# A change to a kernel

A Trainium2 kernel in raw Bass. Each change is traced through the code before it is run; then its result is given, and at the end why.

## The inputs

From the reference program:

~~~python
kernel_name = 'mk_prb_d2_jaxref_r8_cd10b5'
~~~

The reference program's inputs, by name, type and shape:

~~~text
L0_attn_x: float32 [4, 512, 256]
L0_attn_w_qkv: float32 [768, 256]
L0_attn_w_proj: float32 [256, 256]
L0_attn_b_proj: float32 [256]
L0_ffn_gate_w: float32 [16, 256]
L0_ffn_w_gate: float32 [16, 176, 256]
L0_ffn_w_up: float32 [16, 176, 256]
L0_ffn_w_down: float32 [16, 256, 176]
L1_attn_W_in: float32 [512, 256]
L1_attn_b_in: float32 [512]
L1_attn_W_out: float32 [256, 512]
L1_attn_b_out: float32 [256]
L1_attn_gamma: float32 [512]
L1_attn_beta: float32 [512]
L1_ffn_gate_weight: float32 [8, 256]
L1_ffn_w_gate: float32 [8, 176, 256]
L1_ffn_w_up: float32 [8, 176, 256]
L1_ffn_w_down: float32 [8, 256, 176]
L1_ffn_sw_gate: float32 [352, 256]
L1_ffn_sw_up: float32 [352, 256]
L1_ffn_sw_down: float32 [256, 352]
~~~

## The kernel

This version passes the check below. Parts that the changes do not touch are left out, as marked.

~~~python
import concourse.bass as bass
from concourse import mybir
from contextlib import ExitStack
P = 128
BATCH, SEQ, DIM = 4, 512, 256
KD = DIM // P
BLOCKS = SEQ // P
COLS = BATCH * P
HEAD = 32
EPS_ATTN = 1e-15
EPS_NORM = 1e-5
EPS_TOPK = 1e-20
FE = 176
E0, K0 = 16, 6
E1, K1, SHARED = 8, 2, 2
CH0 = E0 * FE // P
CH1 = -(-(E1 + SHARED) * FE // P)
CHUNKS = (CH0, CH1)
UNITS0, UNITS1 = FE // CH0, FE // (CH1 - 1)
UNITS_LAST = FE - (CH1 - 1) * UNITS1
UNITS_SHARED = P - E1 * UNITS1
SHARED_LAST = SHARED * FE - (CH1 - 1) * UNITS_SHARED
assert UNITS0 * CH0 == FE and E1 * UNITS_LAST + SHARED_LAST <= min(P, E0 * UNITS_LAST) and E0 * UNITS1 >= P
HIDDEN = 512
KH = HIDDEN // P
LANES = KH * BATCH
W_SCALE = 64.0
H_SCALE = 64.0
Y_DESCALE = 1.0 / (W_SCALE * H_SCALE)
PIECE = 768
QKV, MISC, CHUNK0, REC = 0, 2, 3, 3 + CH0
SLOTS = REC + 3
EARLY = 8
WARM_UP = 16
STEPS = 10
HALF = STEPS // 2
TICKS = -(-SEQ // STEPS)
SLOTS_T = TICKS * STEPS
SPLIT_AT = (0, 32, 64)
def build(nc, x, weights, consts, vectors, out):
    f32, f16, bf16, i32 = mybir.dt.float32, mybir.dt.float16, mybir.dt.bfloat16, mybir.dt.int32
    ALU, ACT, AX = mybir.AluOpType, mybir.ActivationFunctionType, mybir.AxisListType
    DS = bass.ds
    ctx = ExitStack()
    with ctx:
        def sb(name, shape, dt=f32):
            return ctx.enter_context(nc.sbuf_tensor(name, shape, dt))
        def sem(name):
            return ctx.enter_context(nc.semaphore(name))
        W = sb("W", [P, SLOTS, 2, PIECE], f16)
        stage = sb("stage", [P, 2, PIECE])
        xres = sb("xres", [P, BLOCKS, BATCH, DIM])
        xT = sb("xT", [P, BLOCKS, KD, 2, COLS], f16)
        US = sb("US", [P, LANES, SLOTS_T + 8])
        ring = sb("ring", [P, STEPS, 2 * LANES])
        state_scaled = sb("state_scaled", [P, 2, LANES, HALF])
        h_scale = sb("h_scale", [P, LANES, HALF])
        zbuf = sb("zbuf", [P, 2 * LANES])
        gam = sb("gam", [P, 2 * LANES])
        scr = sb("scr", [P, 8, COLS])
        hh = sb("hh", [P, 2, COLS], f16)
        hl = sb("hl", [P, 2, COLS], f16)
        BD = sb("BD", [P, BATCH, 2, P])
        KS = sb("KS", [P, BATCH, 2, P // HEAD])
# ... lines 65 to 67 left out
        CS = sb("CS", [P, 3, COLS])
# ... lines 69 to 88 left out
        def scratch(n, dt=f32):
            return scr[:, n:n + 2, :].rearrange("p a n -> p (a n)").bitcast(dt)
# ... lines 91 to 97 left out
        oT = scratch(4, f16).rearrange("p (h two n) -> p h two n", h=2, two=2)
        yT = [scr[:, 6, :], scr[:, 7, :]]
        otok = scratch(6).rearrange("p (b d) -> p b d", b=BATCH)
        early = US[:, :, :].rearrange("p a b -> p (a b)")
        US16 = US[:, :, :].rearrange("p a b -> p (a b)").bitcast(f16).rearrange(
            "p (a b two) -> p a b two", a=LANES, two=2)
        def bank(name):
            return ctx.enter_context(nc.psum_tensor(name, [P, 512], f32))
        G = bank("G")
        U = [bank("U0"), bank("U1")]
        C = bank("C")
        Y = [[bank("Y00"), bank("Y01")], [bank("Y10"), bank("Y11")]]
        SUM = P + 1
        IN_G = 2 * BATCH - 6
# ... lines 112 to 125 left out
        pool_order = sem("pool_order")
# ... lines 127 to 161 left out
        x_added = sem("x_added")
        u_done = sem("u_done")
        u_copied = sem("u_copied")
        u_in_ring = sem("u_in_ring")
        z_done = sem("z_done")
        state_done = sem("state_done")
        state_scaled_done = sem("state_scaled_done")
        state_head = sem("state_head")
        states_out = sem("states_out")
        out_stored = sem("out_stored")
        CONSTS_MADE = BATCH + 3
        PHASES = [(0, j) for j in range(BLOCKS)] + [(1, j) for j in range(BLOCKS)]
        PAIRS = (CH0 // 2, CH1 // 2)
        FIRST_TICK = 7
        def chunks_before(layer, j):
            return j * CH0 if layer == 0 else BLOCKS * CH0 + j * CH1
        def tick_of(layer, j, k):
            pairs = (j * PAIRS[0] if layer == 0 else BLOCKS * PAIRS[0] + j * PAIRS[1]) + k
            return pairs - PAIRS[0] - FIRST_TICK
        def has_tick(layer, j, k):
            return 0 <= tick_of(layer, j, k) < TICKS
        def loads(layer, j, k):
            late = PAIRS[0] - 1
            if (layer, j) == (0, 0) and k < (SLOTS - EARLY) // 2:
                return 2, EARLY, 0
            if (layer, j) == (0, BLOCKS - 1) and k >= 1:
                return 1, SLOTS, 1
            if (layer, j) == (1, 0) and k < CH1 - late:
                return 1, SLOTS + late, 0
            return None
        SUM_COPY, SUM_TURN, NORM, NORM_TURN, INPUT_A, INPUT_B = 1, 2, 2, 4, 5, 6
        LOGITS = 5
        EXP = {BLOCKS: (2, 5), BLOCKS + 1: (2, 5), BLOCKS + 2: (4, 5), BLOCKS + 3: (4, 5)}
        ROUTE = {BLOCKS: (2, 6), BLOCKS + 1: (2, 8), BLOCKS + 2: (4, 6), BLOCKS + 3: (5, 1)}
        CW_TURN = {BLOCKS: (2, 8), BLOCKS + 1: (2, 10), BLOCKS + 2: (5, 1), BLOCKS + 3: (5, 4)}
        QUERY, DENOM, NUMER = 7, 8, 9
        O_TURN, PROJECT = 0, 2
        FIRST_DENOM, FIRST_NUMER, FIRST_O_TURN, FIRST_PROJECT = 1, 2, 3, 4
        EARLY_ROUTE = (2, 4, 6)
        SPREAD = (9, 5)
        SPREAD_LAST = 3
        STATES = 6
        def stages(phase):
            layer, j = PHASES[phase]
            own, other = Y[phase % 2], Y[(phase + 1) % 2]
            front = [[] for _ in range(PAIRS[layer])]
            woven = [[] for _ in range(PAIRS[layer])]
            if phase == 0:
                front[FIRST_DENOM].append(("denom", (0, other)))
                front[FIRST_NUMER].append(("numer", (0, other)))
                front[FIRST_O_TURN].append(("o_turn", (0, other)))
                front[FIRST_PROJECT].append(("project", (0, own)))
                for i, k in enumerate(EARLY_ROUTE):
                    woven[k].append(("route", (i + 1, 0)))
                    front[k + 2].append(("cw_turn", (i + 1, C)))
            elif layer == 0:
                front[O_TURN].append(("o_turn", (j, own)))
            if phase:
                front[SUM_COPY].append(("sum_copy", (phase - 1, other)))
                front[SUM_TURN].append(("sum_turn", (phase - 1, other)))
            if 1 <= phase < BLOCKS:
                front[PROJECT].append(("project", (j, own)))
            if 1 <= phase <= BLOCKS:
                r = BLOCKS + phase - 1
                woven[NORM].append(("norm", (phase - 1, 0)))
                woven[NORM + 1].append(("norm", (phase - 1, STEPS)))
                front[NORM_TURN].append(("norm_turn", (r, other)))
                front[LOGITS].append(("logits", (r, other[1])))
                front[INPUT_A].append(("inputs", (phase - 1, 0, other)))
                front[INPUT_B].append(("inputs", (phase - 1, 2, other)))
            if phase < BLOCKS - 1:
                front[QUERY].append(("query", (phase + 1, other)))
                front[DENOM].append(("denom", (phase + 1, other)))
            for r in range(BLOCKS, 2 * BLOCKS):
                if EXP[r][0] == phase:
                    front[EXP[r][1]].append(("exp", (r,)))
                if ROUTE[r][0] == phase:
                    woven[ROUTE[r][1]].append(("route", (r, 0)))
                if CW_TURN[r][0] == phase:
                    front[CW_TURN[r][1]].append(("cw_turn", (r, C)))
            if phase < BLOCKS - 1:
                front[NUMER].append(("numer", (phase + 1, other)))
            if layer == 1:
                front[SPREAD_LAST].append(("spread", (phase, True)))
                if phase + 1 < len(PHASES):
                    front[STATES].append(("states", (j, own)))
            if phase + 1 < len(PHASES):
                front[SPREAD[layer]].append(("spread", (phase + 1, False)))
            if phase == 1:
                front[FIRST_TICK].append(("first_tick", ()))
            elif 1 < phase < BLOCKS:
                front[FIRST_TICK].append(("more_inputs", (phase,)))
            elif phase == BLOCKS + 1:
                front[0].append(("more_inputs", (BLOCKS,)))
            return front, woven
        def run_phase(eng, phase, pair, share):
            layer, j = PHASES[phase]
            front, woven = ([[s for s in at if s[0] in share] for at in table] for table in stages(phase))
            pairs = range(PAIRS[layer])
            kinds = [(has_tick(layer, j, k), loads(layer, j, k)) for k in pairs]
            def cut(k):
                return (k in (0, 1) or front[k] or woven[k] or woven[k - 1] or kinds[k] != kinds[k - 1]
                        or tick_of(layer, j, k) == 1 or (kinds[k][1] and kinds[k][1][0] == 1))
            cuts = [k for k in pairs if cut(k)] + [PAIRS[layer]]
            for a, b in zip(cuts, cuts[1:]):
                for name, args in front[a]:
                    share[name](*args)
                ticks, load = kinds[a]
                def run(k, ticks=ticks, load=load, woven=woven[a]):
                    pieces = [load[0] * (k - load[2]) + load[1] + i for i in range(load[0])] if load else []
                    pair(k, tick_of(layer, j, k) if ticks else None, pieces, woven)
                if b - a == 1:
                    run(a)
                else:
                    with eng.Fori(a, b) as k:
                        run(k)
        def after(eng, semaphore, value):
            if not isinstance(value, int) or value > 0:
                eng.wait_ge(semaphore, value)
        def slot_of(piece):
            return piece - SLOTS + CHUNK0 if isinstance(piece, int) and piece >= SLOTS else piece
        def spreads(phase, last):
            return phase + 1 + max(0, phase - BLOCKS) + last
        uses_of_C = [("cw_turn", 0), ("spread", (0, False))]
        for phase in range(len(PHASES)):
# ... lines 287 to 291 left out
        def spread_before(r):
            return [name for name, _ in uses_of_C[:uses_of_C.index(("cw_turn", r))]].count("spread")
        def out_bias(layer, dh):
            at = 3 * KH + layer * KD + dh
            return vec[:, at:at + 1]
        def spread_slot(phase, last):
            return CS[:, 2 if last else phase % 2, :]
        def states_ready(t):
            return 2 * (t // STEPS) + (1 if t % STEPS < HALF else 2)
        def head_cols(b, h):
            return slice((b * 2 + h) * (P // HEAD), (b * 2 + h + 1) * (P // HEAD))
        block = ctx.enter_context(nc.Block())
        @block.sync
        def _(sp):
            def load_x(j):
                sp.dma_start(xres[:, j, :, :], x[:, P * j:P * j + P, :].rearrange("b t d -> t b d"))\
                  .then_inc(x_loaded[j], 16)
            def load_early(s):
                sp.dma_start(early[:, s * PIECE:(s + 1) * PIECE], weights[s, :, :]).then_inc(early_loaded[s], 16)
            for half in range(2):
                pair = slice(2 * half, 2 * half + 2)
                sp.dma_start(xres[:, 0, pair, :], x[pair, 0:P, :].rearrange("b t d -> t b d"))\
                  .then_inc((x_loaded[0], x0_rest_loaded)[half], 16)
            sp.dma_start(cst[:, :], consts).then_inc(consts_loaded, 16)
            sp.dma_start(vec[:, :], vectors).then_inc(consts_loaded, 16)
            for s in reversed(range(CHUNK0)):
                load_early(s)
            load_x(1)
            load_x(2)
            load_x(3)
            for s in range(CHUNK0, EARLY):
                load_early(s)
            for a in range(2):
                sp.dma_start(stage[:, a, :], weights[EARLY + a, :, :]).then_inc(stage_loaded[a], 16)
            with sp.Fori(EARLY // 2 + 1, (SLOTS + CH1) // 2) as r:
                for a in range(2):
                    sp.wait_ge(pieces_split, 2 * r + a - 1)
                    sp.dma_start(stage[:, a, :], weights[DS(2 * r + a, 1), :, :].rearrange("o p n -> (o p) n"))\
                      .then_inc(stage_loaded[a], 16)
            for j in range(BLOCKS):
                for half in range(2):
                    sp.wait_ge(x_added, 2 * (BLOCKS + j) + half + 1)
                    sp.dma_start(out[2 * half:2 * half + 2, P * j:P * j + P, :].rearrange("b t d -> t b d"),
                                 xres[:, j, 2 * half:2 * half + 2, :]).then_inc(out_stored, 16)
            sp.wait_ge(out_stored, 16 * 2 * BLOCKS)
        @block.tensor
        def _(pe):
            def weight(slot, part, off):
                return W[:, DS(slot, 1), part, off:off + P].rearrange("p o n -> p (o n)")
            PRODUCTS = ((0, 0), (0, 1), (1, 0))
            def split_product(bank_, terms, start=True, stop=True):
                n, count = 0, len(PRODUCTS) * len(terms)
                for w, act in terms:
                    for wp, ap in PRODUCTS:
                        last = nc.tensor.matmul(bank_, w(wp), act(ap), start=start and n == 0,
                                                stop=stop and n == count - 1)
                        n += 1
                return last
            def norm_turn(i, pair):
                for b in range(BATCH):
                    pe.wait_ge(xn_done, BATCH * i + b + 1)
                    for kd in range(KD):
                        last = nc.tensor.transpose(pair[kd][:, b * P:(b + 1) * P], xn[:, b, kd * P:(kd + 1) * P], ident)
                last.then_inc(xn_turned, 1)
# ... lines 356 to 419 left out
                    split_product(pair[dh][:, :], [
                        (lambda p_, h=h: W[:, MISC, p_, h * DIM + dh * P:h * DIM + (dh + 1) * P],
                         lambda p_, h=h: oT[:, h, p_, :]) for h in range(2)], start=False, stop=False)
            def states(j, pair):
                pe.wait_ge(states_out, states_ready(P * (j + 1)))
                for dh in range(KD):
                    def w_out(c, dh=dh):
                        slot, off = (REC + c, HIDDEN) if c < 2 else (REC + 2, (c - 2) * DIM)
                        return lambda p_: W[:, slot, p_, off + dh * P:off + (dh + 1) * P]
                    split_product(pair[dh][:, :], [
                        (w_out(c), lambda p_, c=c: US16[:, BATCH * c:BATCH * (c + 1), P * j + 1:P * j + P + 1, p_])
                        for c in range(KH)], start=False, stop=False)
            def sum_turn(phase, pair):
                pe.wait_ge(y_copied, KD * (phase + 1))
                for half in range(2):
                    for b in range(2):
                        for dh in range(KD):
                            at = b * DIM + dh * P
                            last = nc.tensor.transpose(pair[half][:, at:at + P],
                                                       yT[dh][:, (2 * half + b) * P:(2 * half + b + 1) * P], ident)
                    last.then_inc(y_turned, 1)
            def inputs(j, c0, pair):
                pe.wait_ge(xtail_done, KD * (BLOCKS + j + 1))
                if c0:
                    pe.wait_ge(u_copied, KH * j + c0)
                if j == 0:
                    pe.wait_ge(pieces_split, SLOTS)
                for c in range(c0, c0 + 2):
                    if c == 1:
                        pe.wait_ge(shifted_done, BLOCKS + j + 1)
                    split_product(pair[c - c0][:, :], [
                        (lambda p_, kd=kd: W[:, REC + kd, p_, c * P:(c + 1) * P],
                         lambda p_, kd=kd: xT[:, j, kd, p_, :]) for kd in range(KD)]).then_inc(u_done, 1)
            def spread(phase, last):
                pe.wait_ge(cwT_done, turned_before(phase, last))
                after(pe, spread_copied, spreads(phase, last) - 1)
                nc.tensor.matmul(C[:, :], sel[:, 2 if last else phase // BLOCKS, :],
                                 cwT[:, phase // BLOCKS, phase % BLOCKS, :], start=True, stop=True)\
                  .then_inc(spread_done, 1)
            share = {"spread": spread, "o_turn": o_turn, "project": project, "cw_turn": cw_turn,
                     "sum_turn": sum_turn, "norm_turn": norm_turn, "inputs": inputs, "logits": logits,
                     "query": query, "denom": denom, "numer": numer, "states": states}
            def keys_values(j, b):
                t = BATCH * j + b
                after(pe, kv_copied, t - 1)
                pe.wait_ge(xhead_done, KD * (j + 1))
                n = 0
                for xp, wp in PRODUCTS:
                    if b == 0 and xp == 1:
                        pe.wait_ge(xtail_done, KD * (j + 1))
                    for kd in range(KD):
                        last = nc.tensor.matmul(U[b % 2][:, :], xT[:, j, kd, xp, b * P:(b + 1) * P],
                                                W[:, QKV + kd, wp, DIM:3 * DIM], start=n == 0, stop=n == KD * 3 - 1)
                        n += 1
                last.then_inc(kv_done, 1)
# ... lines 475 to 531 left out
            def last_down(phase, a):
                down(phase, CHUNKS[PHASES[phase][0]] - 2 + a, a, stop=a == 1)
            for phase, (layer, j) in enumerate(PHASES):
                def pair(k, tick, pieces, woven):
                    for a in range(2):
                        gate_up(layer, j, 2 * k + a, a)
                        if not isinstance(k, int) or k:
                            first = isinstance(k, int) and (k, a) == (1, 0)
                            down(phase, 2 * k + a - 2, a, start=first)
                        elif phase:
                            last_down(phase - 1, a)
                run_phase(pe, phase, pair, share)
            last_down(len(PHASES) - 1, 0)
            states(BLOCKS - 1, Y[(len(PHASES) - 1) % 2])
            last_down(len(PHASES) - 1, 1)
            sum_turn(len(PHASES) - 1, Y[(len(PHASES) - 1) % 2])
        @block.scalar
        def _(act):
            def split_head(slot, src):
                nc.scalar.activation(W[:, DS(slot, 1), 0, :].rearrange("p o n -> p (o n)"), src, ACT.Copy,
                                     scale=W_SCALE).then_inc(heads_split, 1)
            def split_early(s):
                act.wait_ge(early_loaded[s], 16)
                split_head(s, early[:, s * PIECE:(s + 1) * PIECE])
            def split_staged(piece, a):
                act.wait_ge(stage_loaded[a], 8 * (piece - EARLY - a) + 16)
                if isinstance(piece, int) and piece >= SLOTS:
                    act.wait_ge(down_done, (BLOCKS - 1) * CH0 + piece - SLOTS + 1)
                split_head(slot_of(piece), stage[:, a, :])
            def norm_turn(i, pair):
                act.wait_ge(xn_turned, i + 1)
                for kd in range(KD):
                    nc.scalar.activation(xT[:, i % BLOCKS, kd, 0, :], pair[kd][:, :], ACT.Copy).then_inc(xhead_done, 1)
# ... lines 565 to 588 left out
            def inputs(j, c0, pair):
                for c in range(c0, c0 + 2):
                    act.wait_ge(u_done, KH * j + c + 1)
                    nc.scalar.activation(US[:, BATCH * c:BATCH * (c + 1), P * j:P * (j + 1)],
                                         pair[c - c0][:, :].rearrange("p (b t) -> p b t", b=BATCH), ACT.Identity,
                                         bias=ubias[:, c:c + 1], scale=1.0 / W_SCALE).then_inc(u_copied, 1)
            def first_tick():
                nc.scalar.activation(ring[:, 0, 0::2], gam[:, 0::2], ACT.Copy).then_inc(state_done, 1)
            def spread(phase, last):
                act.wait_ge(spread_done, spreads(phase, last))
                used = phase if last else phase - 1
                if used > 0:
                    act.wait_ge(h_done, chunks_before(*PHASES[used]))
                nc.scalar.activation(spread_slot(phase, last), C[:, :], ACT.Copy).then_inc(spread_copied, 1)
            share = {"spread": spread, "norm_turn": norm_turn, "exp": exp, "cw_turn": cw_turn, "query": query,
                     "o_turn": o_turn,
                     "sum_copy": sum_copy, "inputs": inputs, "first_tick": first_tick}
            for s in reversed(range(CHUNK0)):
                split_early(s)
            norm_turn(0, Y[1])
            act.wait_ge(ones_made, 2)
            for j in range(BLOCKS):
                for b in range(BATCH):
# ... lines 612 to 633 left out
            def h_head(n, a):
                act.wait_ge(h_done, n + 1)
                nc.scalar.activation(hh[:, a, :], h32[a], ACT.Copy).then_inc(hhead_done, 1)
            def step(tick, i):
                if tick is None:
                    return
                if i == HALF - 1:
                    after(act, states_out, 2 * tick)
                if i == STEPS - 1:
                    act.wait_ge(states_out, 2 * tick + 1)
                act.wait_ge(z_done, STEPS * tick + i + 1)
                nc.scalar.activation(ring[:, (i + 1) % STEPS, 0::2], zbuf[:, 1::2], ACT.Tanh).then_inc(state_done, 1)
            for phase, (layer, j) in enumerate(PHASES):
                def pair(k, tick, pieces, woven):
                    n = chunks_before(layer, j) + 2 * k
                    for a in range(2):
                        step(tick, HALF * a)
                        silu(n + a, a)
                        for i in range(1, HALF - 1):
                            step(tick, HALF * a + i)
                        if a or phase or not isinstance(k, int) or k:
                            h_head(n + a - 1, 1 - a)
                        step(tick, HALF * a + HALF - 1)
                    for a, piece in enumerate(pieces):
                        split_staged(piece, piece % 2 if len(pieces) == 1 else a)
                run_phase(act, phase, pair, share)
            n = chunks_before(*PHASES[-1]) + CHUNKS[1]
            act.wait_ge(down_done, n - 2)
            h_head(n - 1, 1)
            sum_copy(len(PHASES) - 1, Y[(len(PHASES) - 1) % 2])
        @block.vector
        def _(dve):
            ordered = [0]
            def mark(ins):
                ordered[0] += 1
                return ins.then_inc(dve_order, 1)
            def settle():
                dve.wait_ge(dve_order, ordered[0])
# ... lines 672 to 700 left out
            def norm_turn(i, pair):
                for kd in range(KD):
                    dve.wait_ge(xhead_done, KD * i + kd + 1)
                    nc.vector.tensor_tensor(xT[:, i % BLOCKS, kd, 1, :], pair[kd][:, :], xT[:, i % BLOCKS, kd, 0, :],
                                            ALU.subtract).then_inc(xtail_done, 1)
            def split_tail(slot, count, src):
                dve.wait_ge(heads_split, count + 1)
                dst = W[:, DS(slot, 1), :, :].rearrange("p o h n -> p (o h) n")
                nc.vector.scalar_tensor_tensor(out=dst[:, 1, :], in0=src, scalar=W_SCALE, in1=dst[:, 0, :],
                                               op0=ALU.mult, op1=ALU.subtract).then_inc(pieces_split, 1)
            def logits(r, bank_):
                E = (E0, E1)[r // BLOCKS]
# ... lines 713 to 722 left out
            def route(r, part):
                layer = r // BLOCKS
                E, K = ((E0, K0), (E1, K1))[layer]
# ... lines 726 to 799 left out
            def o_turn(j, pair):
                for h in range(2):
                    dve.wait_ge(ohead_done, 2 * j + h + 1)
                    nc.vector.scalar_tensor_tensor(out=oT[:, h, 1, :], in0=pair[h][:, :], scalar=H_SCALE,
                                                   in1=oT[:, h, 0, :],
                                                   op0=ALU.mult, op1=ALU.subtract).then_inc(otail_done, 1)
            def sum_turn(phase, pair):
                j = PHASES[phase][1]
                for half in range(2):
                    dve.wait_ge(y_turned, 2 * phase + half + 1)
                    nc.vector.tensor_tensor(xres[:, j, 2 * half:2 * half + 2, :], xres[:, j, 2 * half:2 * half + 2, :],
                                            pair[half][:, :].rearrange("p (b d) -> p b d", b=2), ALU.add)\
                      .then_inc(x_added, 1)
                if phase < BLOCKS:
                    dve.wait_ge(x_added, 2 * (phase + 1))
            share = {"logits": logits, "route": route, "denom": denom, "numer": numer, "o_turn": o_turn,
                     "sum_turn": sum_turn, "norm": norm, "norm_turn": norm_turn}
            def block_stats(j):
                dve.wait_ge(x_loaded[j], 16)
                for b in range(BATCH):
                    if (j, b) == (0, 2):
                        dve.wait_ge(x0_rest_loaded, 16)
                    norm(j, b, False)
# ... lines 823 to 844 left out
            for g in reversed(range(2 * BATCH)):
                b, h, kv = g // 2, g % 2, kvsum[g]
                nc.vector.tensor_tensor(BD[:, b, h, :], mask, kv[:, 0:P], ALU.mult).then_inc(kvsum_masked, 1)
                nc.vector.tensor_tensor(KS[:, b, h, :], mask[:, ::HEAD], kv[:, P:SUM].broadcast_to([P, P // HEAD]),
                                        ALU.mult).then_inc(kvsum_masked, 1)
            dve.wait_ge(pieces_split, EARLY)
            mark(nc.vector.memset(US[:, :, SEQ:SLOTS_T + 8], 0.0))
            def step(tick, i):
                if tick is None:
                    return
                if i % HALF == 0:
                    dve.wait_ge(u_in_ring, 2 * tick + i // HALF + 1)
                dve.wait_ge(state_done, STEPS * tick + i + 1)
                nc.vector.tensor_tensor_scan(zbuf[:, :], gam[:, :], ring[:, i, :], 0.0, ALU.mult, ALU.add)\
                  .then_inc(z_done, 1)
            def gated(n, a):
                dve.wait_ge(silu_done, n + 1)
                dve.wait_ge(up_done, n + 1)
                after(dve, htail_done, n - 1)
                nc.vector.tensor_tensor(h32[a], sg[a], U[a][:, :], ALU.mult).then_inc(gated_done, 1)
            def routed(phase, last, n, a):
                dve.wait_ge(gated_done, n + 1)
                dve.wait_ge(spread_copied, spreads(phase, last))
                nc.vector.tensor_tensor(h32[a], h32[a], spread_slot(phase, last), ALU.mult).then_inc(h_done, 1)
            for phase, (layer, j) in enumerate(PHASES):
                def pair(k, tick, pieces, woven):
                    def step_and(i):
                        step(tick, i)
                        for name, (block_, first) in woven:
                            share[name](block_, first + i)
                    n = chunks_before(layer, j) + 2 * k
                    for a in range(2):
                        step_and(HALF * a)
                        if a or not isinstance(k, int) or k:
                            routed(phase, False, n + a - 1, 1 - a)
                        elif phase:
                            routed(phase - 1, phase > BLOCKS, n - 1, 1)
                        for i in range(1, HALF - 1):
                            step_and(HALF * a + i)
                        gated(n + a, a)
                        step_and(HALF * a + HALF - 1)
                    for a, piece in enumerate(pieces):
                        split_tail(slot_of(piece), piece, stage[:, piece % 2 if len(pieces) == 1 else a, :])
                run_phase(dve, phase, pair, share)
            routed(len(PHASES) - 1, True, chunks_before(*PHASES[-1]) + CHUNKS[1] - 1, 1)
            dve.wait_ge(down_done, chunks_before(*PHASES[-1]) + CHUNKS[1])
            nc.vector.tensor_scalar(yT[1], Y[(len(PHASES) - 1) % 2][1][:, :], Y_DESCALE, out_bias(1, 1),
                                    ALU.mult, ALU.add)\
              .then_inc(y_copied, 1)
            sum_turn(len(PHASES) - 1, Y[(len(PHASES) - 1) % 2])
        @block.gpsimd
        def _(pool):
            nc.gpsimd.memset(zeros[:, :], 0.0).then_inc(zeros_made, 1)
            def split_tail(s, heads, n):
                scaled = early[:, s * PIECE:(s + 1) * PIECE]
                pool.wait_ge(heads_split, heads + 1)
                nc.gpsimd.tensor_scalar(scaled, scaled, W_SCALE, None, ALU.mult).then_inc(early_scaled, 1)
                pool.wait_ge(early_scaled, n + 1)
                if n == 1:
                    pool.wait_ge(pieces_split, CHUNK0)
                nc.gpsimd.tensor_tensor(W[:, s, 1, :], scaled, W[:, s, 0, :], ALU.subtract).then_inc(pieces_split, 1)
# ... lines 906 to 909 left out
            for b in range(BATCH):
                nc.gpsimd.tensor_copy(gam[:, :].rearrange("p (c b two) -> p c b two", b=BATCH, two=2)[:, :, b, 1],
                                      vec[:, 0:KH]).then_inc(consts_made, 1)
            nc.gpsimd.tensor_tensor(ubias[:, :], vec[:, KH:2 * KH], vec[:, 2 * KH:3 * KH], ALU.add)\
              .then_inc(consts_made, 1)
            nc.gpsimd.tensor_copy(identb[:, :], ident).then_inc(consts_made, 1)
            nc.gpsimd.memset(h_scale[:, :, :], H_SCALE).then_inc(pool_order, 1)
            nc.gpsimd.memset(sel[:, :, :], 0.0).then_inc(pool_order, 1)
            pool.wait_ge(pool_order, 2)
            for r, at in enumerate(SPLIT_AT):
                nc.gpsimd.memset(sel[at:at + E0, :, :], 1.0).then_inc(pool_order, 1)
                pool.wait_ge(pool_order, 3 + r)
                for n, units in enumerate((UNITS0, UNITS1, UNITS_LAST)):
                    rows = sel[at:at + E0, n, :]
                    done = 2 * (3 * r + n)
# ... lines 925 to 933 left out
            def h_tail(n, a):
                pool.wait_ge(hhead_done, n + 1)
                nc.gpsimd.tensor_tensor(hl[:, a, :], h32[a], hh[:, a, :], ALU.subtract).then_inc(htail_done, 1)
            def rows_of(half, which):
                return ring[:, half * HALF:(half + 1) * HALF, which::2].rearrange("p r l -> p l r")
            def take_u(tick, half):
                nc.gpsimd.tensor_copy(rows_of(half, 1), US[:, :, DS(STEPS * tick + half * HALF, HALF)])\
                  .then_inc(u_in_ring, 1)
            def keep_states(tick, half):
                span = US16[:, :, DS(STEPS * tick + half * HALF, HALF), :]
                kept = state_scaled[:, half, :, :]
                nc.gpsimd.tensor_tensor(kept, rows_of(half, 0), h_scale[:, :, :], ALU.mult)\
                  .then_inc(state_scaled_done, 1)
                pool.wait_ge(state_scaled_done, 2 * tick + half + 1)
                nc.gpsimd.tensor_copy(span[:, :, :, 0], kept).then_inc(state_head, 1)
                pool.wait_ge(state_head, 2 * tick + half + 1)
                nc.gpsimd.tensor_tensor(span[:, :, :, 1], kept, span[:, :, :, 0], ALU.subtract)\
                  .then_inc(states_out, 1)
            def first_tick():
                pool.wait_ge(u_copied, KH)
                take_u(0, 0)
            def more_inputs(blocks):
                pool.wait_ge(u_copied, KH * blocks)
            share = {"first_tick": first_tick, "more_inputs": more_inputs}
            for phase, (layer, j) in enumerate(PHASES):
                def pair(k, tick, pieces, woven):
                    n = chunks_before(layer, j) + 2 * k
                    if tick is not None:
                        pool.wait_ge(state_done, STEPS * tick + 1)
                        if not isinstance(tick, int) or tick:
                            keep_states(tick - 1, 1)
                        take_u(tick, 1)
                    if phase or not isinstance(k, int) or k:
                        h_tail(n - 1, 1)
                    if tick is not None:
                        pool.wait_ge(state_done, STEPS * tick + HALF + 1)
                        keep_states(tick, 0)
                        take_u(tick + 1, 0)
                    h_tail(n, 0)
                run_phase(pool, phase, pair, share)
            h_tail(chunks_before(*PHASES[-1]) + CHUNKS[1] - 1, 1)
def kernel(**inputs):
    import numpy as np
# ... lines 977 to 983 left out
        rows = np.full((chunks, P), -1)
        at, at_last = 0, 0
        for first, count, units in parts:
# ... lines 987 to 1004 left out
    def rows_of_down(w):
        return np.swapaxes(w, 1, 2).reshape(-1, DIM)
# ... lines 1007 to 1009 left out
    w_in, w_out = over_rows(a["L1_attn_W_in"]), over_rows(a["L1_attn_W_out"])
# ... lines 1011 to 1013 left out
    last = np.zeros((P, PIECE), qkv.dtype)
# ... lines 1015 to 1024 left out
    def column(v):
        return v.reshape(-1, P).T
# ... lines 1027 to 1033 left out
    aps = [nc.dram_tensor(n, v.shape, f32, kind="ExternalInput").ap() for n, v in arrays.items()]
    out = nc.dram_tensor("out", x.shape, f32, kind="ExternalOutput").ap()
# ... lines 1036 to 1039 left out
~~~

## The check

Each version is built for the chip and then run in the instruction-level simulator with its race detector on. The run must end, and the outputs must be finite and agree with the reference within bounds. A version can fail by a data race, a semaphore race, a deadlock, NaN or inf, wrong values, a read of memory that it has not written, or a refusal by the build. The simulator fills memory that was never written with NaN and refuses most reads of bytes that still belong to an earlier tile.

## Change 1, to the kernel above

~~~diff
--- before.py
+++ after.py
@@ -35,7 +35,7 @@
 STEPS = 10
 HALF = STEPS // 2
 TICKS = -(-SEQ // STEPS)
-SLOTS_T = TICKS * STEPS
+RING_T = 2 * P
 SPLIT_AT = (0, 32, 64)
 def build(nc, x, weights, consts, vectors, out):
     f32, f16, bf16, i32 = mybir.dt.float32, mybir.dt.float16, mybir.dt.bfloat16, mybir.dt.int32
@@ -51,10 +51,8 @@
         stage = sb("stage", [P, 2, PIECE])
         xres = sb("xres", [P, BLOCKS, BATCH, DIM])
         xT = sb("xT", [P, BLOCKS, KD, 2, COLS], f16)
-        US = sb("US", [P, LANES, SLOTS_T + 8])
-        ring = sb("ring", [P, STEPS, 2 * LANES])
-        state_scaled = sb("state_scaled", [P, 2, LANES, HALF])
-        h_scale = sb("h_scale", [P, LANES, HALF])
+        RING = sb("RING", [P, RING_T, 2 * LANES])
+        SH = sb("SH", [P, 2, LANES, P], f16)
         zbuf = sb("zbuf", [P, 2 * LANES])
         gam = sb("gam", [P, 2 * LANES])
         scr = sb("scr", [P, 8, COLS])
@@ -98,9 +96,7 @@
         oT = scratch(4, f16).rearrange("p (h two n) -> p h two n", h=2, two=2)
         yT = [scr[:, 6, :], scr[:, 7, :]]
         otok = scratch(6).rearrange("p (b d) -> p b d", b=BATCH)
-        early = US[:, :, :].rearrange("p a b -> p (a b)")
-        US16 = US[:, :, :].rearrange("p a b -> p (a b)").bitcast(f16).rearrange(
-            "p (a b two) -> p a b two", a=LANES, two=2)
+        early = RING[:, :, :].rearrange("p a b -> p (a b)")
         def bank(name):
             return ctx.enter_context(nc.psum_tensor(name, [P, 512], f32))
         G = bank("G")
@@ -162,12 +158,12 @@
         x_added = sem("x_added")
         u_done = sem("u_done")
         u_copied = sem("u_copied")
-        u_in_ring = sem("u_in_ring")
         z_done = sem("z_done")
         state_done = sem("state_done")
-        state_scaled_done = sem("state_scaled_done")
-        state_head = sem("state_head")
+        states_head = sem("states_head")
         states_out = sem("states_out")
+        attend_done = sem("attend_done")
+        attended = sem("attended")
         out_stored = sem("out_stored")
         CONSTS_MADE = BATCH + 3
         PHASES = [(0, j) for j in range(BLOCKS)] + [(1, j) for j in range(BLOCKS)]
@@ -200,7 +196,8 @@
         EARLY_ROUTE = (2, 4, 6)
         SPREAD = (9, 5)
         SPREAD_LAST = 3
-        STATES = 6
+        STATES_SPLIT = {0: (3, (6, 6, 7, 7)), 1: (5, (1, 1, 2, 2)), 2: (6, (1, 1, 2, 2)), 3: (7, (5, 5, 6, 6))}
+        ATTEND = {0: (3, 8), 1: (5, 3), 2: (6, 3)}
         def stages(phase):
             layer, j = PHASES[phase]
             own, other = Y[phase % 2], Y[(phase + 1) % 2]
@@ -243,8 +240,13 @@
                 front[NUMER].append(("numer", (phase + 1, other)))
             if layer == 1:
                 front[SPREAD_LAST].append(("spread", (phase, True)))
-                if phase + 1 < len(PHASES):
-                    front[STATES].append(("states", (j, own)))
+            for block_, (at_phase, pairs) in STATES_SPLIT.items():
+                for c in range(KH):
+                    if at_phase == phase:
+                        front[pairs[c]].append(("split_states", (block_, c)))
+            for block_, (at_phase, pair_) in ATTEND.items():
+                if at_phase == phase:
+                    front[pair_].append(("attend", (block_, other)))
             if phase + 1 < len(PHASES):
                 front[SPREAD[layer]].append(("spread", (phase + 1, False)))
             if phase == 1:
@@ -254,14 +256,14 @@
             elif phase == BLOCKS + 1:
                 front[0].append(("more_inputs", (BLOCKS,)))
             return front, woven
-        def run_phase(eng, phase, pair, share):
+        def run_phase(eng, phase, pair, share, steps=False):
             layer, j = PHASES[phase]
             front, woven = ([[s for s in at if s[0] in share] for at in table] for table in stages(phase))
             pairs = range(PAIRS[layer])
             kinds = [(has_tick(layer, j, k), loads(layer, j, k)) for k in pairs]
             def cut(k):
                 return (k in (0, 1) or front[k] or woven[k] or woven[k - 1] or kinds[k] != kinds[k - 1]
-                        or tick_of(layer, j, k) == 1 or (kinds[k][1] and kinds[k][1][0] == 1))
+                        or (steps and kinds[k][0]) or (kinds[k][1] and kinds[k][1][0] == 1))
             cuts = [k for k in pairs if cut(k)] + [PAIRS[layer]]
             for a, b in zip(cuts, cuts[1:]):
                 for name, args in front[a]:
@@ -296,8 +298,18 @@
             return vec[:, at:at + 1]
         def spread_slot(phase, last):
             return CS[:, 2 if last else phase % 2, :]
-        def states_ready(t):
-            return 2 * (t // STEPS) + (1 if t % STEPS < HALF else 2)
+        def inputs_of(j, c):
+            first = P * j % RING_T
+            return RING[:, first:first + P, 1 + 2 * BATCH * c:2 * BATCH * (c + 1):2].rearrange("p t b -> p b t")
+        def states_of(j, c):
+            first = P * j % RING_T + 1
+            return RING[:, first:min(first + P, RING_T), 2 * BATCH * c:2 * BATCH * (c + 1):2]\
+                .rearrange("p t b -> p b t")
+        def states_held(j, part, c):
+            n = min(P, RING_T - P * j % RING_T - 1)
+            return SH[:, part, BATCH * c:BATCH * (c + 1), 0:n]
+        def wraps(j):
+            return P * (j + 1) % RING_T == 0
         def head_cols(b, h):
             return slice((b * 2 + h) * (P // HEAD), (b * 2 + h + 1) * (P // HEAD))
         block = ctx.enter_context(nc.Block())
@@ -420,15 +432,20 @@
                     split_product(pair[dh][:, :], [
                         (lambda p_, h=h: W[:, MISC, p_, h * DIM + dh * P:h * DIM + (dh + 1) * P],
                          lambda p_, h=h: oT[:, h, p_, :]) for h in range(2)], start=False, stop=False)
-            def states(j, pair):
-                pe.wait_ge(states_out, states_ready(P * (j + 1)))
-                for dh in range(KD):
-                    def w_out(c, dh=dh):
-                        slot, off = (REC + c, HIDDEN) if c < 2 else (REC + 2, (c - 2) * DIM)
-                        return lambda p_: W[:, slot, p_, off + dh * P:off + (dh + 1) * P]
-                    split_product(pair[dh][:, :], [
-                        (w_out(c), lambda p_, c=c: US16[:, BATCH * c:BATCH * (c + 1), P * j + 1:P * j + P + 1, p_])
-                        for c in range(KH)], start=False, stop=False)
+            def w_out(c, part):
+                slot, off = (REC + c, HIDDEN) if c < 2 else (REC + 2, (c - 2) * DIM)
+                return W[:, slot, part, off:off + DIM]
+            def attend(j, pair):
+                pe.wait_ge(states_out, KH * (j + 1))
+                for b in range(BATCH):
+                    n, bank_ = 0, pair[b // 2][:, b % 2 * DIM:(b % 2 + 1) * DIM]
+                    for c in range(KH):
+                        for sp_, wp in PRODUCTS:
+                            last = nc.tensor.matmul(bank_, SH[:, sp_, BATCH * c + b, :], w_out(c, wp),
+                                                    start=n == 0, stop=n == 3 * KH - 1)
+                            n += 1
+                    if b % 2:
+                        last.then_inc(attend_done, 1)
             def sum_turn(phase, pair):
                 pe.wait_ge(y_copied, KD * (phase + 1))
                 for half in range(2):
@@ -458,7 +475,7 @@
                   .then_inc(spread_done, 1)
             share = {"spread": spread, "o_turn": o_turn, "project": project, "cw_turn": cw_turn,
                      "sum_turn": sum_turn, "norm_turn": norm_turn, "inputs": inputs, "logits": logits,
-                     "query": query, "denom": denom, "numer": numer, "states": states}
+                     "query": query, "denom": denom, "numer": numer, "attend": attend}
             def keys_values(j, b):
                 t = BATCH * j + b
                 after(pe, kv_copied, t - 1)
@@ -542,7 +559,7 @@
                             last_down(phase - 1, a)
                 run_phase(pe, phase, pair, share)
             last_down(len(PHASES) - 1, 0)
-            states(BLOCKS - 1, Y[(len(PHASES) - 1) % 2])
+            attend(BLOCKS - 1, Y[len(PHASES) % 2])
             last_down(len(PHASES) - 1, 1)
             sum_turn(len(PHASES) - 1, Y[(len(PHASES) - 1) % 2])
         @block.scalar
@@ -589,11 +606,18 @@
             def inputs(j, c0, pair):
                 for c in range(c0, c0 + 2):
                     act.wait_ge(u_done, KH * j + c + 1)
-                    nc.scalar.activation(US[:, BATCH * c:BATCH * (c + 1), P * j:P * (j + 1)],
+                    if j >= 2 and c == 0:
+                        act.wait_ge(z_done, P * (j - 1))
+                    nc.scalar.activation(inputs_of(j, c),
                                          pair[c - c0][:, :].rearrange("p (b t) -> p b t", b=BATCH), ACT.Identity,
                                          bias=ubias[:, c:c + 1], scale=1.0 / W_SCALE).then_inc(u_copied, 1)
-            def first_tick():
-                nc.scalar.activation(ring[:, 0, 0::2], gam[:, 0::2], ACT.Copy).then_inc(state_done, 1)
+            def split_states(j, c):
+                act.wait_ge(state_done, P * (j + 1))
+                after(act, attend_done, 2 * j)
+                if c == 0 and wraps(j):
+                    nc.scalar.activation(SH[:, 0, :, P - 1], RING[:, 0, ::2], ACT.Copy, scale=H_SCALE)
+                nc.scalar.activation(states_held(j, 0, c), states_of(j, c), ACT.Copy, scale=H_SCALE)\
+                  .then_inc(states_head, 1)
             def spread(phase, last):
                 act.wait_ge(spread_done, spreads(phase, last))
                 used = phase if last else phase - 1
@@ -602,7 +626,7 @@
                 nc.scalar.activation(spread_slot(phase, last), C[:, :], ACT.Copy).then_inc(spread_copied, 1)
             share = {"spread": spread, "norm_turn": norm_turn, "exp": exp, "cw_turn": cw_turn, "query": query,
                      "o_turn": o_turn,
-                     "sum_copy": sum_copy, "inputs": inputs, "first_tick": first_tick}
+                     "sum_copy": sum_copy, "inputs": inputs, "split_states": split_states}
             for s in reversed(range(CHUNK0)):
                 split_early(s)
             norm_turn(0, Y[1])
@@ -637,12 +661,11 @@
             def step(tick, i):
                 if tick is None:
                     return
-                if i == HALF - 1:
-                    after(act, states_out, 2 * tick)
-                if i == STEPS - 1:
-                    act.wait_ge(states_out, 2 * tick + 1)
-                act.wait_ge(z_done, STEPS * tick + i + 1)
-                nc.scalar.activation(ring[:, (i + 1) % STEPS, 0::2], zbuf[:, 1::2], ACT.Tanh).then_inc(state_done, 1)
+                t = STEPS * tick + i
+                if t >= SEQ:
+                    return
+                act.wait_ge(z_done, t + 1)
+                nc.scalar.activation(RING[:, (t + 1) % RING_T, ::2], zbuf[:, 1::2], ACT.Tanh).then_inc(state_done, 1)
             for phase, (layer, j) in enumerate(PHASES):
                 def pair(k, tick, pieces, woven):
                     n = chunks_before(layer, j) + 2 * k
@@ -656,7 +679,7 @@
                         step(tick, HALF * a + HALF - 1)
                     for a, piece in enumerate(pieces):
                         split_staged(piece, piece % 2 if len(pieces) == 1 else a)
-                run_phase(act, phase, pair, share)
+                run_phase(act, phase, pair, share, steps=True)
             n = chunks_before(*PHASES[-1]) + CHUNKS[1]
             act.wait_ge(down_done, n - 2)
             h_head(n - 1, 1)
@@ -805,6 +828,8 @@
                                                    op0=ALU.mult, op1=ALU.subtract).then_inc(otail_done, 1)
             def sum_turn(phase, pair):
                 j = PHASES[phase][1]
+                if phase >= BLOCKS:
+                    dve.wait_ge(attended, 2 * (j + 1))
                 for half in range(2):
                     dve.wait_ge(y_turned, 2 * phase + half + 1)
                     nc.vector.tensor_tensor(xres[:, j, 2 * half:2 * half + 2, :], xres[:, j, 2 * half:2 * half + 2, :],
@@ -812,8 +837,31 @@
                       .then_inc(x_added, 1)
                 if phase < BLOCKS:
                     dve.wait_ge(x_added, 2 * (phase + 1))
+            def first_tick():
+                dve.wait_ge(u_copied, KH)
+                settle()
+            def more_inputs(blocks):
+                dve.wait_ge(u_copied, KH * blocks)
+            def split_states(j, c):
+                dve.wait_ge(states_head, KH * j + c + 1)
+                if c == 0 and wraps(j):
+                    nc.vector.scalar_tensor_tensor(out=SH[:, 1, :, P - 1], in0=RING[:, 0, ::2],
+                                                   scalar=H_SCALE, in1=SH[:, 0, :, P - 1],
+                                                   op0=ALU.mult, op1=ALU.subtract)
+                nc.vector.scalar_tensor_tensor(out=states_held(j, 1, c), in0=states_of(j, c),
+                                               scalar=H_SCALE, in1=states_held(j, 0, c),
+                                               op0=ALU.mult, op1=ALU.subtract).then_inc(states_out, 1)
+            def attend(j, pair):
+                dve.wait_ge(x_added, 2 * (j + 1))
+                for half in range(2):
+                    dve.wait_ge(attend_done, 2 * j + half + 1)
+                    rows = xres[:, j, 2 * half:2 * half + 2, :]
+                    nc.vector.scalar_tensor_tensor(out=rows, in0=pair[half][:, :].rearrange("p (b d) -> p b d", b=2),
+                                                   scalar=Y_DESCALE, in1=rows, op0=ALU.mult, op1=ALU.add)\
+                      .then_inc(attended, 1)
             share = {"logits": logits, "route": route, "denom": denom, "numer": numer, "o_turn": o_turn,
-                     "sum_turn": sum_turn, "norm": norm, "norm_turn": norm_turn}
+                     "attend": attend, "sum_turn": sum_turn, "norm": norm, "norm_turn": norm_turn, "first_tick": first_tick,
+                     "more_inputs": more_inputs, "split_states": split_states}
             def block_stats(j):
                 dve.wait_ge(x_loaded[j], 16)
                 for b in range(BATCH):
@@ -848,14 +896,15 @@
                 nc.vector.tensor_tensor(KS[:, b, h, :], mask[:, ::HEAD], kv[:, P:SUM].broadcast_to([P, P // HEAD]),
                                         ALU.mult).then_inc(kvsum_masked, 1)
             dve.wait_ge(pieces_split, EARLY)
-            mark(nc.vector.memset(US[:, :, SEQ:SLOTS_T + 8], 0.0))
+            mark(nc.vector.memset(RING[:, 0, ::2], 0.0))
             def step(tick, i):
                 if tick is None:
                     return
-                if i % HALF == 0:
-                    dve.wait_ge(u_in_ring, 2 * tick + i // HALF + 1)
-                dve.wait_ge(state_done, STEPS * tick + i + 1)
-                nc.vector.tensor_tensor_scan(zbuf[:, :], gam[:, :], ring[:, i, :], 0.0, ALU.mult, ALU.add)\
+                t = STEPS * tick + i
+                if t >= SEQ:
+                    return
+                after(dve, state_done, t)
+                nc.vector.tensor_tensor_scan(zbuf[:, :], gam[:, :], RING[:, t % RING_T, :], 0.0, ALU.mult, ALU.add)\
                   .then_inc(z_done, 1)
             def gated(n, a):
                 dve.wait_ge(silu_done, n + 1)
@@ -885,12 +934,13 @@
                         step_and(HALF * a + HALF - 1)
                     for a, piece in enumerate(pieces):
                         split_tail(slot_of(piece), piece, stage[:, piece % 2 if len(pieces) == 1 else a, :])
-                run_phase(dve, phase, pair, share)
+                run_phase(dve, phase, pair, share, steps=True)
             routed(len(PHASES) - 1, True, chunks_before(*PHASES[-1]) + CHUNKS[1] - 1, 1)
             dve.wait_ge(down_done, chunks_before(*PHASES[-1]) + CHUNKS[1])
             nc.vector.tensor_scalar(yT[1], Y[(len(PHASES) - 1) % 2][1][:, :], Y_DESCALE, out_bias(1, 1),
                                     ALU.mult, ALU.add)\
               .then_inc(y_copied, 1)
+            attend(BLOCKS - 1, Y[len(PHASES) % 2])
             sum_turn(len(PHASES) - 1, Y[(len(PHASES) - 1) % 2])
         @block.gpsimd
         def _(pool):
@@ -913,12 +963,11 @@
             nc.gpsimd.tensor_tensor(ubias[:, :], vec[:, KH:2 * KH], vec[:, 2 * KH:3 * KH], ALU.add)\
               .then_inc(consts_made, 1)
             nc.gpsimd.tensor_copy(identb[:, :], ident).then_inc(consts_made, 1)
-            nc.gpsimd.memset(h_scale[:, :, :], H_SCALE).then_inc(pool_order, 1)
             nc.gpsimd.memset(sel[:, :, :], 0.0).then_inc(pool_order, 1)
-            pool.wait_ge(pool_order, 2)
+            pool.wait_ge(pool_order, 1)
             for r, at in enumerate(SPLIT_AT):
                 nc.gpsimd.memset(sel[at:at + E0, :, :], 1.0).then_inc(pool_order, 1)
-                pool.wait_ge(pool_order, 3 + r)
+                pool.wait_ge(pool_order, 2 + r)
                 for n, units in enumerate((UNITS0, UNITS1, UNITS_LAST)):
                     rows = sel[at:at + E0, n, :]
                     done = 2 * (3 * r + n)
@@ -934,43 +983,13 @@
             def h_tail(n, a):
                 pool.wait_ge(hhead_done, n + 1)
                 nc.gpsimd.tensor_tensor(hl[:, a, :], h32[a], hh[:, a, :], ALU.subtract).then_inc(htail_done, 1)
-            def rows_of(half, which):
-                return ring[:, half * HALF:(half + 1) * HALF, which::2].rearrange("p r l -> p l r")
-            def take_u(tick, half):
-                nc.gpsimd.tensor_copy(rows_of(half, 1), US[:, :, DS(STEPS * tick + half * HALF, HALF)])\
-                  .then_inc(u_in_ring, 1)
-            def keep_states(tick, half):
-                span = US16[:, :, DS(STEPS * tick + half * HALF, HALF), :]
-                kept = state_scaled[:, half, :, :]
-                nc.gpsimd.tensor_tensor(kept, rows_of(half, 0), h_scale[:, :, :], ALU.mult)\
-                  .then_inc(state_scaled_done, 1)
-                pool.wait_ge(state_scaled_done, 2 * tick + half + 1)
-                nc.gpsimd.tensor_copy(span[:, :, :, 0], kept).then_inc(state_head, 1)
-                pool.wait_ge(state_head, 2 * tick + half + 1)
-                nc.gpsimd.tensor_tensor(span[:, :, :, 1], kept, span[:, :, :, 0], ALU.subtract)\
-                  .then_inc(states_out, 1)
-            def first_tick():
-                pool.wait_ge(u_copied, KH)
-                take_u(0, 0)
-            def more_inputs(blocks):
-                pool.wait_ge(u_copied, KH * blocks)
-            share = {"first_tick": first_tick, "more_inputs": more_inputs}
             for phase, (layer, j) in enumerate(PHASES):
                 def pair(k, tick, pieces, woven):
                     n = chunks_before(layer, j) + 2 * k
-                    if tick is not None:
-                        pool.wait_ge(state_done, STEPS * tick + 1)
-                        if not isinstance(tick, int) or tick:
-                            keep_states(tick - 1, 1)
-                        take_u(tick, 1)
                     if phase or not isinstance(k, int) or k:
                         h_tail(n - 1, 1)
-                    if tick is not None:
-                        pool.wait_ge(state_done, STEPS * tick + HALF + 1)
-                        keep_states(tick, 0)
-                        take_u(tick + 1, 0)
                     h_tail(n, 0)
-                run_phase(pool, phase, pair, share)
+                run_phase(pool, phase, pair, {})
             h_tail(chunks_before(*PHASES[-1]) + CHUNKS[1] - 1, 1)
 def kernel(**inputs):
     import numpy as np
~~~

### Trace

1. Hunks in diff order:
- `SLOTS_T` goes and `RING_T = 256` arrives.
- `US`, `ring`, `state_scaled`, `h_scale` are replaced by `RING` [P,256,32] f32 and `SH` [P,2,16,128] f16. `early` now views `RING`.
- Semaphores `u_in_ring`, `state_scaled_done`, `state_head` go; `states_head`, `attend_done`, `attended` arrive.
- `STATES_SPLIT` and `ATTEND` schedule the new stages. `run_phase` gains `steps`.
- Helpers `inputs_of`, `states_of`, `states_held`, `wraps` are added.
- PE: `states` into the own Y pair becomes `attend` into the other pair.
- ACT: inputs go to RING, `split_states` is added, `first_tick` is removed, steps use numeric t.
- DVE: `attend`, `split_states`, `first_tick`, `more_inputs`, an `attended` wait, and a slot-0 memset.
- Pool: the ring work is removed and `pool_order` is renumbered.

2. Space. Old: US 16·528·4 = 33792, ring 1280, state_scaled 640, h_scale 320, sum 36032 B. New: 32768 + 8192 = 40960 B, so growth is 4928 B. Printed large buffers: W 28·2·768·2 = 86016, stage 6144, xres 16384, xT 16384, RING+SH 40960, zbuf+gam 256, scr 16384, hh+hl 4096, BD 4096, KS 128, CS 6144: 196992 B. The Trainium skill's SBUF page gives about 208 KiB usable, leaving about 15,800 B for the unprinted allocations (`sel`, `cwT`, `cst`, `vec`, others). The total cannot be formed; some risk stays open. `early` needs 8·768 = 6144 floats and RING holds 8192.

3. Tick geometry. CH0 = 22, CH1 = 14, pairs 11 and 7. `tick_of` is 11j+k−18 in layer 0 and 26+7j+k in layer 1. Tick 0 is phase 1 pair 7; tick 51 is phase 7 pair 4. With `steps=True` every ticking pair is a cut, and the next non-ticking pair differs in `kinds`, so `t = STEPS * tick + i` is always a Python int on ACT and DVE. At tick 51 only t = 510 and 511 run on both engines. PE and Pool do not use the numeric step.

4. Recurrence. State 0 is `memset(RING[:, 0, ::2], 0.0)`, marked, and `first_tick` does `settle()`. Scan 0 needs no state wait. Scan t uses `after(dve, state_done, t)`; ACT waits `z_done, t + 1` and writes slot (t+1)%256. Thus `state_done` = t means state t exists, and the zbuf read of step t−1 has ended. Do removed Pool waits leave `gam` unordered for DVE? `gated` keeps `after(dve, htail_done, n - 1)`, and Pool issues every `htail_done` after the gam copies and the waited `pool_order` chain, long before phase 1 pair 7. That orders it.

5. Inputs. Columns 1+8c, 3+8c, 5+8c, 7+8c match lanes 4c+b, and the slice gives [P,4,128] like the rearranged bank. Block 2 overwrites slots 0..127 after `z_done` ≥ 128; at phase 3 pair 5 (tick 20) 200 scans have been issued. Block 3 waits for 256 at phase 4 pair 5 (tick 31), with 310 issued. Availability: block 1 is needed at t=128, tick 12, phase 2 pair 8; `more_inputs(2)` waits `u_copied` 8 at pair 7. Block 2 is needed at tick 25 and awaited at tick 22. Block 3 is needed at tick 38 (phase 5 pair 5) and awaited at phase 5 pair 0. No starvation or stale input here.

6. Does an early weight still occupy RING when inputs arrive? PE's `pe.wait_ge(pieces_split, SLOTS)` for j = 0 precedes `u_done`, so all 8 early pieces are split. The slot-0 memset follows `pieces_split` ≥ 8.

7. State overwrite. Block 0's states sit in slots 1..128; slot 1 is rewritten at t=256, tick 25, phase 3 pair 10. The splits are at pairs 6,6,7,7. ACT's rewrite waits for `z_done` 257, from a scan that DVE issues after its tail splits; VectorE is strict FIFO. Block 1: slots 129..255 plus slot 0, split at phase 5 pairs 1–2; slot 129 is rewritten at tick 38, pair 5, and slot 0 at t=511. Block 2 is split at phase 6 and slots 1..128 are not rewritten. Block 3: `state_done` 512 comes from phase 7 pair 4, before front[5].

8. Coverage of SH. j=0: first=1, stop 129, n=min(128,255)=128. j=1: 129..255, n=127, and `wraps(1)` fills column 127 from slot 0. j=2 and j=3 repeat this. Every byte PE reads is written. The wrap instructions carry no increment; the following c=0 instruction on the same strict-FIFO engine carries `states_head` or `states_out`, the last of which PE awaits. Part 1 reads the head after `states_head` 4j+1.

9. SH reuse: `after(act, attend_done, 2 * j)`. Split 1 (phase 5 pair 1) needs attend 0 (phase 3 pair 8); split 2 (phase 6 pair 1) needs attend 1 (phase 5 pair 3); split 3 needs attend 2 (phase 6 pair 3). All are issued earlier. DVE's part-1 write follows `states_head`, hence the same wait.

10. `attend` values. Stationary [128,128] f16, moving `w_out` [128,256] f16, output 256 columns of one bank. Twelve products per b, start at 0, stop at 11. b=1's start clears bits over the bank, but b=0's group has ended and its data stays, as the PSUM page of the Trainium skill states. SH column i is state 128j+1+i, as before. Scales 64·64 are removed by `Y_DESCALE`; the output is token-major and adds straight to xres. REC slots 25..27 are not reused, since layer-1 pieces land in 3..16.

11. Bank reuse at phase 3 pair 8, Y[0]: the last users are `inputs(2, 2)` copies at pair 6. ACT issues its splits after them, and PE waits `states_out` 4 through DVE, so the copies are over. Query, denom and numer are absent in phase 3. At phase 5 pair 3, Y[0] was filled by `sum_turn(4)`. Does PE overwrite before DVE reads? In DVE's front[2], `sum_turn` is appended before splits c=2,3, so `states_out` 8 follows those reads. Phase 6 is the same on Y[1]; the final attend uses Y[0] after `sum_turn(6)` likewise.

12. Next writer: `down` of phase 4 into Y[0] needs h chunks that DVE routes after its `attend(0)`; `down` itself is left out, but it reads hh and hl, whose production follows that. DVE reads half 0 while PE writes half 1: different banks.

13. xres. DVE `attend` waits `x_added` 2(j+1); `norm` of block j ran at phase j+1, earlier on DVE, and `attend`'s wait for `attend_done` covers it, since PE raises that after `states_out`, which DVE raises after `norm`. `sum_turn` in layer 1 waits `attended` 2(j+1): 2, 4, 6 come from phases 3, 5, 6, and 8 from the tail. Stores wait for the later `x_added`.

14. Cycles? Phase 5 pair 1: DVE waits on ACT, which waits in `sum_copy` on phase 4's last downs, made in pair 0 from h already routed. Phase 3 pair 8: DVE waits for PE, whose pair 7 needs only routed 13 and gated 15, both done in DVE's pair 7. Final: PE's attend needs splits at pairs 5 and 6 only; DVE's last `routed` comes first. None closes a loop.

15. Pool renumbering: sel memset makes 1, then 2, 3, 4 match `2 + r`. Lines 925–933 are left out; the printed `done = 2 * (3 * r + n)` has no base from the removed memset. New operands are strided SBUF or one PSUM input; no Pool operand is in PSUM.

16. Weighing: no printed line yields a fault. The riskiest access is PE's attend overwriting Y[0] at phase 5 pair 3, closed by DVE's order `sum_turn` then `split_states` before `states_out` 8. The remaining doubts are the unprinted allocations and the wrap instructions without an increment. The forecast is a pass.

Verdict before the run: it passes the check (chance of passing: 79 in 100).

### Result

The version passed the check. It also gave the right result on a Trainium2 chip.

## Why change 1 passed

A near version failed with a data race:

~~~text
RaceCondition: Single-core race (core 0)
READ(RING) without proper synchronization with prior op WRITE(RING) which is Activation instruction #602, but this READ is only synchronized with Activation instructions through #600.
Prior Instruction I-6574 : ACT Activation wait:S[z_done]>=280 out=[dt.float32@RING_set+768:[[8192, 128], [2, 16]]] in=[dt.float32@zbuf_set+1:[[32, 128], [2, 16]], 0, 1, 0] func=ActivationFunctionType.Tanh  update:S[state_done]++1
[cut]
~~~

From that version to this one (the hunks that bear on the fault; 8 others are left out):

~~~diff
--- before.py
+++ after.py
@@ -196,6 +197,6 @@
         SPREAD = (9, 5)
         SPREAD_LAST = 3
-        STATES = 6
-        STATES_SPLIT, STATES_SPLIT_LAST = (2, 3, 4, 5), (5, 5, 6, 6)
+        STATES_SPLIT = {0: (3, (6, 6, 7, 7)), 1: (5, (1, 1, 2, 2)), 2: (6, (1, 1, 2, 2)), 3: (7, (5, 5, 6, 6))}
+        ATTEND = {0: (3, 8), 1: (5, 3), 2: (6, 3)}
         def stages(phase):
             layer, j = PHASES[phase]
@@ -240,9 +241,11 @@
             if layer == 1:
                 front[SPREAD_LAST].append(("spread", (phase, True)))
-                split_at = STATES_SPLIT if phase + 1 < len(PHASES) else STATES_SPLIT_LAST
+            for block_, (at_phase, pairs) in STATES_SPLIT.items():
                 for c in range(KH):
-                    front[split_at[c]].append(("split_states", (j, c)))
-                if phase + 1 < len(PHASES):
-                    front[STATES].append(("states", (j, own)))
+                    if at_phase == phase:
+                        front[pairs[c]].append(("split_states", (block_, c)))
+            for block_, (at_phase, pair_) in ATTEND.items():
+                if at_phase == phase:
+                    front[pair_].append(("attend", (block_, other)))
             if phase + 1 < len(PHASES):
                 front[SPREAD[layer]].append(("spread", (phase + 1, False)))
~~~

The fragile spot is `RING` with `RING_T = 2 * P`: state 257 replaces state 1 in slot 1. That write is step t = 256, tick 25, phase 3 pair 10. `STATES_SPLIT` entry `0: (3, (6, 6, 7, 7))` puts all of block 0's splits at phase 3 pairs 6 and 7. ACT reads before its own rewrite, and DVE's tail splits precede the scan that `act.wait_ge(z_done, t + 1)` needs.

The near version split block j in layer 1, block 0 first at phase 4 pair 2. Tick 27 had just ended there, so 280 states existed and states 257 to 280 lay in slots 1 to 24. The message's write has `z_done>=280` and offset 768 = 24·32: state 280 in slot 24, inside block 0's range. `state_done` ≥ 128 covers none of these writes. The reader is not named; likely it is ACT's first head split. ACT's own `z_done` ≥ 280 wait proves only state 279's write, likely #600, with an `h_head` between. Synchronising that read would still have left overwritten states (not run).

The same hunks bring in `attend`, with its own group in the other Y pair and an add into `xres`, in place of `states`, which added into the layer-1 accumulation; no printed line shows that the earlier split alone would have required this. The deciding rule, reading a ring slot before its reuse, comes from the code; the message shows the missed order.

The trace in hindsight. Step 7 decided it: slot 1 rewritten at tick 25, splits at pairs 6 and 7. It recounts correctly.

Step 14 is false in "needs only routed 13 and gated 15": `gated` 15 itself waits for `up_done` 16, which PE's pair 7 produces, so PE cannot need it there. What `gate_up` does wait for is left out.

Steps 12 and 14 lean on left-out `down`, `gate_up` and `sum_copy`; step 15 on the left-out Pool lines. The pass settles the space left for unprinted allocations, the pool count and, for the checker, the wrap instructions without an increment. The chip run gave the right result. Step 16 ranks the Y[0] reuse as riskiest, while the near failure was in the RING lifetime that step 7 closed.

To carry over. When a full-length buffer becomes a ring, compute for each block the step that rewrites its first slot and check that every reader on every engine is issued and ordered before it. A wait that the wanted data exists does not show that it is still there.
